# A change to a kernel

A Trainium2 kernel in Tile. Each change is traced through the code before it is run; then its result is given, and at the end why.

## The inputs

From the reference program:

~~~python
kernel_name = 'mk_conv_preact_d4_conv_nchw192_6d5073'
~~~

The reference program's inputs, by name, type and shape:

~~~text
x: float32 [2, 192, 96, 96]
L0_conv_w_reduce: float32 [180, 192]
L0_conv_b_reduce: float32 [180]
L0_conv_w_offset: float32 [360, 180]
L0_conv_b_offset: float32 [360]
L0_conv_w_dcnw: float32 [180, 180, 3, 3]
L0_conv_b_dcnw: float32 [180]
L0_conv_w_dcnh: float32 [180, 180, 3, 3]
L0_conv_b_dcnh: float32 [180]
L0_conv_w_expand: float32 [192, 180]
L0_conv_b_expand: float32 [192]
L0_conv_w_attn: float32 [2, 180]
L0_conv_b_attn: float32 [2]
L1_conv_merge_w: float32 [192, 192, 1, 1]
L1_conv_merge_b: float32 [192]
L2_conv_Wk: float32 [192, 192]
L2_conv_Wv: float32 [192, 192]
L2_conv_Wr: float32 [192, 192]
L2_conv_Wo: float32 [192, 192]
L2_conv_ln_g: float32 [192]
L2_conv_ln_b: float32 [192]
L2_conv_w_decay: float32 [192]
L2_conv_u: float32 [192]
L3_conv_W_in: float32 [768, 192]
L3_conv_conv_w: float32 [384, 1, 4]
L3_conv_conv_b: float32 [384]
L3_conv_W_x: float32 [44, 384]
L3_conv_W_dt: float32 [384, 12]
L3_conv_b_dt: float32 [384]
L3_conv_A_log: float32 [384, 16]
L3_conv_D: float32 [384]
L3_conv_W_out: float32 [192, 384]
~~~

## The kernel

This version passes the check below. Parts that the changes do not touch are left out, as marked.

~~~python
from contextlib import ExitStack
import concourse.bass as bass
from concourse import mybir
from concourse.masks import make_identity
F32 = mybir.dt.float32
I32 = mybir.dt.int32
AF = mybir.ActivationFunctionType
ALU = mybir.AluOpType
AX = mybir.AxisListType
PSUM = bass.MemoryType.PSUM
DRAM = bass.MemoryType.DRAM
B, C, H, W = 2, 192, 96, 96
HW = H * W
P = 128
CH = 96
CM, MH = 180, 90
G, CG, KK = 10, 18, 9
NS = 2 * G * KK
PITCH = 106
FRAME = 4
CW = 194
QW = 98
REACH = 2
PS = 4
WS = PS + 2 * REACH
WN = WS * WS
MIDDLE = (WS - 1) / 2
LT = P
TILES = ((8, 16), (4, 32), (32, 4))
STRIPS = 12
NT = STRIPS * 6 + 3 + 4
# ... lines 32 to 37 stand in the diff
N512 = HW // 512
KCH = -(-G * KK * CG // P)
EPS = 1e-5
DI, NST, DTR = 384, 16, 12
ND = DI // P
def rows_of(ap, n):
    return bass.AP(ap.tensor, ap.offset, [[0, n], [1, ap.size()]])
def halves(ap):
    return ap.rearrange("(k p) t -> p k t", k=2)
class Net:
    def __init__(self, tc, ctx, ins):
        self.tc, self.nc, self.ins = tc, tc.nc, ins
        nc = self.nc
        self.const = ctx.enter_context(tc.tile_pool(name="const", bufs=1))
        self.dram = ctx.enter_context(tc.tile_pool(name="dram", bufs=1, space=DRAM))
# ... lines 53 to 57 left out
    def load(self, name, shape, src=None, pool=None):
        t = (pool or self.const).tile(shape, F32, name=f"sb_{name}")
        self.nc.sync.dma_start(out=t, in_=self.ins[name] if src is None else src)
# ... lines 61 to 65 left out
    def gn(self, layer, b, stats):
# ... lines 67 to 69 left out
        with tc.tile_pool(name=f"gn{layer}{b}", bufs=1) as sm, tc.tile_pool(
# ... lines 71 to 95 left out
    def stats_of(self, src, b, stats):
        nc, tc = self.nc, self.tc
        with tc.tile_pool(name=f"st{b}", bufs=4 - 2 * b) as sb:
            for n in range(0, N512, 3):
                xt = sb.tile([CH, 2, 3 * 512], F32, name="xt")
# ... lines 101 to 107 left out
    def layer0(self, x, out):
        nc, tc, ins = self.nc, self.tc, self.ins
        new = [self.new_stats(1, b) for b in range(B)]
        with ExitStack() as ctx:
            wp = ctx.enter_context(tc.tile_pool(name="w0", bufs=1))
            xp_d, o_d, f_d, u_d, top = [], [], [], [], []
            for b in range(B):
                xp_d.append(self.dram.tile([PITCH, PITCH, CW], F32, name=f"xp_d{b}"))
                o_d.append(self.dram.tile([OB + HW + OA, 2 * NS], F32, name=f"o_d{b}"))
                f_d.append(self.dram.tile([2, CM, HW], F32, name=f"f_d{b}"))
                u_d.append(self.dram.tile([NT * LT, 2 * NS], F32, name=f"u_d{b}"))
                top.append(wp.tile([P, 8], F32, name=f"top{b}"))
# ... lines 120 to 122 left out
            with tc.tile_pool(name="wn0", bufs=1) as wn:
                first = self.new_stats(0, 0)
# ... lines 125 to 128 left out
                with tc.tile_pool(name="r0", bufs=4) as sb, tc.tile_pool(
                    name="r0p", bufs=6, space=PSUM
                ) as ps:
                    con = self.near_constants(wn, at_d)
# ... lines 133 to 144 left out
                with tc.tile_pool(name="r1", bufs=2) as sb:
# ... lines 146 to 165 left out
    def reduce_constants(self, wn, xp_d, o_d):
# ... lines 167 to 169 left out
        with tc.tile_pool(name="wr0", bufs=1) as wr, tc.tile_pool(
            name="wrp0", bufs=2, space=PSUM
        ) as ps:
# ... lines 173 to 222 left out
            for b in range(B):
                for lo, hi in ((0, F), (F + H, PITCH)):
                    rows = xp_d[b][lo:hi].rearrange("y x c -> (y x c)")
# ... lines 226 to 245 left out
    def reduce0(self, x, gn, wall, bias, xp_d, o_d, sb, ps, name, queue):
        nc = self.nc
        cut = (CM + 2 * NS) // 2
        def load(p0):
            xt = sb.tile([CH, 2, P], F32, name="xt")
            nc.sync.dma_start(out=xt, in_=halves(x)[:, :, p0 : p0 + P])
            return xt
        xt = load(0)
        for p0 in range(0, HW, P):
# ... lines 255 to 257 left out
            if p0 + P < HW:
                xt = load(p0 + P)
# ... lines 260 to 300 left out
        at = (first + (a - 1) * W - 1) * 2 * NS + 3 * a * c
# ... lines 302 to 306 left out
    def near_constants(self, wn, at_d):
        nc, tc, ins = self.nc, self.tc, self.ins
        con = {}
        base = wn.tile([P, len(TILES), 2, NS], F32, name="base")
        with tc.tile_pool(name="pl0", bufs=1) as tmp:
            lane = tmp.tile([P, 1], F32, name="lane")
# ... lines 313 to 322 left out
            def count(out, v, step, n):
# ... lines 324 to 328 left out
            at = tmp.tile([P, len(TILES), 4], F32, name="at")
            inner = tmp.tile([P, 2], F32, name="inner")
            whole = tmp.tile([P, 1], F32, name="whole")
            for kind, (rows, columns) in enumerate(TILES):
# ... lines 333 to 337 left out
                for a, (v, n) in enumerate(((row, rows), (column, columns))):
                    first = at[:, kind, 2 * a + 1 : 2 * a + 2]
# ... lines 340 to 366 left out
            for kind, (t0, n) in enumerate(((0, nt), (nt, 3), (nt + 3, 4))):
                for a in range(2):
                    nc.vector.tensor_tensor(
                        where[:, t0 : t0 + n, 2 * a : 2 * a + 2],
                        at[:, kind, 2 * a : 2 * a + 2].unsqueeze(1).to_broadcast([P, n, 2]),
                        corner[:, a, t0 : t0 + n].unsqueeze(2).to_broadcast([P, n, 2]),
# ... lines 373 to 375 left out
        con["base"] = base
        step = wn.tile([P, WS], F32, name="step")
        for w in range(WS):
            nc.vector.memset(step[:, w : w + 1], float(w))
        con["step"] = step
        num = wn.tile([P, NS], F32, name="num")
        ramp(num, [[1, NS]], 1)
        con["num"] = num
        numt = wn.tile([P, NT], F32, name="numt")
        ramp(numt, [[256, NT]], 0)
        con["numt"] = numt
        ones = wn.tile([P, 1], F32, name="ones")
        nc.vector.memset(ones, 1.0)
        con["ones"] = ones
        mid = wn.tile([P, 1], F32, name="mid")
        nc.vector.memset(mid, -MIDDLE)
        con["mid"] = mid
        one = wn.tile([1, P], F32, name="one")
# ... lines 394 to 410 stand in the diff
        for cv in range(2):
            for c in range(0, CM, CO):
                for half in range(2):
                    lo, hi = max(c, half * MH), min(c + CO, half * MH + MH)
                    if lo < hi:
                        nc.gpsimd.dma_start(
                            out=bo[cv * CO + lo - c : cv * CO + hi - c, c // CO : c // CO + 1],
                            in_=ins["b_dcn"][lo - half * MH : hi - half * MH, cv, half : half + 1],
                        )
        con["bo"] = bo
        return con
    def near0(self, b, xp_d, o_d, u_d, f_d, sums, far, top, con, aside=None):
        nc, tc = self.nc, self.tc
        with ExitStack() as ctx:
            sb = ctx.enter_context(tc.tile_pool(name=f"n0{b}", bufs=2))
# ... lines 426 to 432 stand in the diff
            tot = s1.tile([P, NO, STRIPS + 1], F32, name="tot")
            lst = s1.tile([P, NT, 8], F32, name="lst")
            origin = FRAME - REACH
            def positions(kind, tile, y0, x0):
                rows, columns = TILES[kind]
                raw = sb.tile([P, 2 * NS], F32, name="raw")
                if y0 + rows > H + PS:
                    rows = PS
                    nc.gpsimd.memset(raw, 0.0)
                nc.sync.dma_start(
                    out=raw[: rows * columns],
                    in_=bass.AP(
                        o_d.tensor,
                        o_d.offset + (OB + y0 * W + x0) * 2 * NS,
                        [[2 * NS * W, rows], [2 * NS, columns], [1, 2 * NS]],
                    ),
                )
                yield
                u = s4.tile([P, 2, NS], F32, name="u")
                nc.vector.tensor_tensor(
                    u.rearrange("p a (s t e) -> p t (a s) e", t=KK, e=2),
                    raw.rearrange("p (t s e) -> p t s e", t=KK, e=2),
                    con["base"][:, kind].rearrange("p a (s t e) -> p t (a s) e", t=KK, e=2),
                    ALU.add,
                )
                nc.sync.dma_start(
                    out=u_d[tile * LT : (tile + 1) * LT], in_=u.rearrange("p a s -> p (a s)")
                )
                yield u
                away = s1.tile([P, 2, NS], F32, name="away")
                nc.scalar.activation(away, u, AF.Abs, bias=con["mid"])
                yield
                out = s1.tile([P, NS], F32, name="out")
                nc.vector.tensor_tensor(out, away[:, 0], away[:, 1], ALU.max)
                nc.vector.scalar_tensor_tensor(
                    out, out, MIDDLE, con["num"], ALU.is_gt, ALU.mult
# ... lines 469 to 486 left out
            def windows(corners):
                xw = sb.tile([P, 8, XW], F32, name="xw")
                for i, (y, x) in enumerate(corners):
                    y, x = y + origin, x + origin
                    for e in range(2):
                        nc.gpsimd.dma_start(
                            out=xw[e * WN : (e + 1) * WN, i],
                            in_=xp_d[y : y + WS, x : x + WS, e * CM // 2 : e * CM // 2 + XW],
                        )
                return xw
            def products(h, g):
# ... lines 498 to 501 left out
                nc.vector.tensor_tensor(
                    sp.rearrange("p s (y x) -> p s y x", x=WS),
                    hy.unsqueeze(3).to_broadcast([P, n, WS, WS]),
                    hx.unsqueeze(2).to_broadcast([P, n, WS, WS]),
# ... lines 506 to 508 left out
            def turn(sp):
                n = 2 * KK
                st = ss.tile([P, n, LT], F32, name="st")
                for i, q0 in enumerate(range(0, n, 4)):
                    m = min(4, n - q0)
                    pt = pst.tile([P, 512], F32, name="pt").rearrange("p (s w) -> p s w", w=LT)
# ... lines 515 to 518 left out
                            self.ident,
                        )
                    if i % 2:
                        nc.vector.tensor_copy(st[:, q0 : q0 + m], pt[:, :m])
                    else:
                        nc.scalar.copy(st[:, q0 : q0 + m], pt[:, :m])
                return st
# ... lines 526 to 544 stand in the diff
                        pvs = [pst.tile([P, 512], F32, name="pt") for e in range(2)]
                    for h in range(nh):
                        win, r0, c0, nr, ncol, _, _ = patches[4 * h + i]
                        w = n * nr * ncol
                        for q in range(2):
                            pair, s0 = (q, 0) if l < 2 else (0, q * KK)
                            g = 2 * l + pair
                            lane = h * 64 + q * 32
                            for e in range(2):
                                nc.tensor.matmul(
                                    pvs[e][lane : lane + 32, j * w : (j + 1) * w],
                                    xw[e * WN : (e + 1) * WN, win, g * CG : g * CG + 32],
                                    sts[pair][e * WN : (e + 1) * WN].rearrange(
                                        "p s (r c) -> p s r c", c=TILES[kind][1]
                                    )[:, s0 : s0 + n, r0 : r0 + nr, c0 : c0 + ncol],
                                    start=True,
                                    stop=True,
                                    tile_position=(e * WN, lane),
                                )
                    if j + 1 < together:
# ... lines 565 to 630 stand in the diff
                r0, n = lo - first, hi - lo
                nc.vector.tensor_tensor(
                    fa[:, :, r0 : r0 + n, W:],
                    fa[:, :, r0 : r0 + n, W:],
                    ed[:, :, lo + 2 : hi + 2],
                    ALU.add,
                )
                rows = fa[:, :, r0 : r0 + n, 2 : 2 + W]
                nc.vector.tensor_reduce(tot[:, :, i], rows, AX.XY, ALU.add)
                for c in range(NO):
                    f = sb.tile([P, 8 * W], F32, name="f")
                    nc.gpsimd.tensor_scalar(
                        f[:, : n * W].rearrange("p (y x) -> p y x", x=W),
                        rows[:, c],
                        con["bo"][:, c : c + 1],
# ... lines 646 to 648 left out
                    for cv in range(2):
                        m = min(CO, CM - c * CO)
                        nc.gpsimd.dma_start(
                            out=f_d[cv, c * CO : c * CO + m, lo * W : hi * W],
                            in_=f[cv * CO : cv * CO + m, : n * W],
                        )
# ... lines 655 to 660 stand in the diff
                rows, columns = TILES[kind]
                for e in range(4 if kind == 2 else 3):
# ... lines 663 to 668 stand in the diff
                            (a, r, c, min(4, H + 2 - y), min(4, W + 2 - x), r, c)
                        )
                        corners.append((y - 1, x - 1))
                    size = (
                        min(rows, H + 2 - corners[0][0] - 1),
                        min(columns, W + 2 - corners[0][1] - 1),
                    )
                    tiles.append(
                        ((6 * i + 3 * j + e, nt + e, nt + 3 + e)[kind], corners, size, patches)
                    )
                return tiles
            def finish(kind, i, j, pf):
                if kind == 2:
                    nc.vector.tensor_copy(ed, pf)
                else:
                    ny, nx = pf.shape[2:]
                    to = fa[:, :, :ny, 48 * j : 48 * j + nx]
                    nc.vector.tensor_tensor(to, to, pf, ALU.add)
                if kind == 1 or j:
# ... lines 688 to 697 left out
            ctx.enter_context(
# ... lines 699 to 706 left out
            xws, us, hs, sps = {}, {}, {}, []
# ... lines 708 to 732 left out
            sts = {0: [turn(sps[0]), turn(sps[1])]}
            make(3)
            turned = 2
            conv, pf = iter(()), None
            def convolved(n, main, more):
                nonlocal pf
                (kind, i, j), e, tile = work[n]
                if e == 0:
                    ny, nx = ((8, 48), (2, 96), (H + 2, 2))[kind]
                    pf = psf.tile([P, NO, 512], F32, name="pf")[:, :, : (ny + 2) * (nx + 2)]
                    pf = pf.rearrange("p c (y x) -> p c y x", x=nx + 2)
                last = n + 1 == len(work) or work[n + 1][1] == 0
                for _ in convolve(pf, main, more, kind, e, split(kind, *tile[2:]), e == 0, last):
                    yield
                if last:
                    finish(kind, i, j, pf)
            for k, (n, l) in enumerate(stages):
                chunk, e, tile = work[n]
                size, patches = tile[2:]
                kind = chunk[0]
                if l == 0:
                    if n + 1 < len(work):
                        xws[n + 1] = windows(work[n + 1][2][1])
# ... lines 756 to 761 left out
                    hat = hatted(k + 3)
                    hs[k + 3] = next(hat)
                two = k + 1 < len(stages) and stages[k + 1][1] < 2
                if k + 1 < len(stages):
                    sts[k + 1] = [turn(sps[turned])]
                    turned += 1
# ... lines 768 to 784 stand in the diff
                if l == 1:
                    next(steps, None)
                    next(steps, None)
                if two:
                    sts[k + 1].append(turn(sps[turned]))
                    turned += 1
# ... lines 791 to 794 left out
                if l == 2:
                    next(where, None)
                    next(conv, None)
                    conv = convolved(n, main, more)
            for _ in conv:
                pass
            total = s1.tile([P, NO], F32, name="total")
            nc.vector.tensor_reduce(total, tot, AX.X, ALU.add)
            nc.vector.scalar_tensor_tensor(
                total, con["bo"], float(HW), total, ALU.mult, ALU.add
            )
            for c in range(NO):
                for cv in range(2):
                    m = min(CO, CM - c * CO)
                    nc.sync.dma_start(
                        out=sums[cv, c * CO : c * CO + m].unsqueeze(1),
                        in_=total[cv * CO : cv * CO + m, c : c + 1],
                    )
            more = s1.tile([P, 2], F32, name="more")
            nc.vector.tensor_reduce(
                more[:, 0:1], lst[:, :, 7:8].rearrange("p n o -> p (n o)"), AX.X, ALU.max
# ... lines 816 to 819 left out
            nc.vector.tensor_tensor(
                lst, lst, con["numt"].unsqueeze(2).to_broadcast([P, NT, 8]), ALU.add
# ... lines 822 to 836 left out
            nc.tensor.matmul(pm[:, 0:1], con["one"], m2, start=True, stop=True)
# ... lines 838 to 840 left out
    def far0(self, b, xp_d, o_d, f_d, sums_d):
        nc, tc, ins = self.nc, self.tc, self.ins
        S = G * KK
        with ExitStack() as ctx:
            wp = ctx.enter_context(tc.tile_pool(name=f"w0f{b}", bufs=1))
            sb = ctx.enter_context(tc.tile_pool(name=f"d0{b}", bufs=1))
            pst = ctx.enter_context(tc.tile_pool(name=f"d0t{b}", bufs=2, space=PSUM))
            psf = ctx.enter_context(tc.tile_pool(name=f"d0f{b}", bufs=2, space=PSUM))
# ... lines 849 to 853 left out
            wd = wp.tile([P, 2, KCH, CM], F32, name="wd")
            full = (KCH - 1) * P
            for cv in range(2):
                src = ins["w_dcn"][cv]
# ... lines 858 to 886 left out
            with tc.For_i(0, HW // P, 1) as ti:
# ... lines 888 to 896 left out
                place = sb.tile([P, 2, 1], F32, name="place")
# ... lines 898 to 927 left out
                wt = sb.tile([P, 2, 2, NS], F32, name="wt")
# ... lines 929 to 959 left out
                    val = sb.tile([P, S, CG], F32, name="val")
# ... lines 961 to 974 left out
                    pf = psf.tile([MH, 2, P], F32, name="pf")
# ... lines 976 to 989 left out
                    part = sb.tile([MH, 2, 1], F32, name="part")
# ... lines 991 to 1006 left out
        def new(shape=(), dt=F32):
# ... lines 1008 to 1032 left out
        def split(x, by):
            q = floor(scalar(x, 0.5, ALU.add, 1.0 / by, ALU.mult))
            return q, plus(q, -by, x)
# ... lines 1036 to 1048 left out
        lane = sm.tile([P, 1], F32, name="lane")
# ... lines 1050 to 1059 left out
        cv, rest = split(rest, 2 * KK)
        tap, odd = split(rest, 2)
        ky, kx = split(tap, 3)
# ... lines 1063 to 1066 left out
        first = plus(row, 2 * NS, s)
# ... lines 1068 to 1077 left out
        low = floor(pos)
        part = [None, both(pos, low, ALU.subtract)]
        part[0] = scalar(part[1], -1.0, ALU.mult, 1.0, ALU.add)
        spot, weight, inside, at = None, [], [], []
# ... lines 1082 to 1157 left out
    def expand0(self, b, x, out, f_d, sums, few, wex, bex, wat, bat, new):
        nc, tc = self.nc, self.tc
        T = 512
        with tc.tile_pool(name=f"e0{b}", bufs=3) as sb, tc.tile_pool(
            name=f"e0s{b}", bufs=1
        ) as sm, tc.tile_pool(name=f"e0p{b}", bufs=4, space=PSUM) as ps, tc.tile_pool(
            name=f"e0q{b}", bufs=1, space=PSUM
        ) as pa:
# ... lines 1166 to 1203 left out
            at = sm.tile([P, 2], F32, name="at")
# ... lines 1205 to 1208 left out
            extra = sm.tile([P, FEW, C], F32, name="extra")
# ... lines 1210 to 1231 left out
            for n in range(HW // T):
# ... lines 1233 to 1239 left out
                xt = sb.tile([CH, 2, T], F32, name="xt")
# ... lines 1241 to 1276 left out
    def layer1(self, x, out, stats):
        nc, tc = self.nc, self.tc
        R = 16
        T = R * W
        new = [self.new_stats(2, b) for b in range(B)]
        gns = [self.gn(1, b, stats[b]) for b in range(B)]
        with tc.tile_pool(name="w1", bufs=1) as wp, tc.tile_pool(
            name="l1", bufs=2
        ) as sb, tc.tile_pool(name="l1p", bufs=4, space=PSUM) as ps:
            wm = self.load_halves("w_merge", C, wp)
            bm = self.load("b_merge", [CH, 2], pool=wp)
            for b in range(B):
                for r in range(0, H, R):
                    lo, hi = max(r - 1, 0), min(r + R + 1, H)
                    i0, n = lo - (r - 1), hi - lo
                    xt = sb.tile([CH, 2, R + 2, W], F32, name="xt")
# ... lines 1293 to 1356 left out
    def layer2(self, x, out, stats):
        nc, tc, ins = self.nc, self.tc, self.ins
        T = 512
        NC = HW // T
        HP = P // 2
        FAR = 60.0
        new = [self.new_stats(3, b) for b in range(B)]
        gns = [self.gn(2, b, stats[b]) for b in range(B)]
        with ExitStack() as ctx:
            wp = ctx.enter_context(tc.tile_pool(name="w2", bufs=1))
            sb = ctx.enter_context(tc.tile_pool(name="l2", bufs=2))
            s3 = ctx.enter_context(tc.tile_pool(name="l2s", bufs=3))
# ... lines 1369 to 1374 stand in the diff
            pr = ctx.enter_context(tc.tile_pool(name="l2r", bufs=1, space=PSUM))
            pm = ctx.enter_context(tc.tile_pool(name="l2m", bufs=2, space=PSUM))
            plain = {n: self.load_halves(f"w_{n}", C, wp) for n in "kvr"}
            def packed(name):
                t = wp.tile([P, 2], F32, name=f"p_{name}")
                src = ins[name]
                nc.sync.dma_start(out=t[:CH, 0:1], in_=src[:, 0:1])
                nc.sync.dma_start(out=t[CH:, 0:1], in_=src[: P - CH, 1:2])
                for e in range(2):
                    nc.sync.dma_start(out=t[e * HP : (e + 1) * HP, 1:2], in_=src[P - CH :, 1:2])
# ... lines 1385 to 1389 left out
            nu = wp.tile([P, 2], F32, name="nu")
            nc.vector.tensor_scalar(nu, u, -1.0, None, ALU.mult)
# ... lines 1392 to 1401 left out
            def parts(g):
                if g < 2:
                    return [(slice(0, P), g)]
                return [(slice(e * HP, (e + 1) * HP), e) for e in range(2)]
            def center_one(g, h):
                pt = pm.tile([P, T], F32, name="pm")
                n = h(g)[0].shape[-1]
                for i in range(2):
                    for to, b in parts(g):
                        at, k = (slice(0, P), b) if i == 0 else (slice(b * HP, (b + 1) * HP), 2)
                        nc.tensor.matmul(
# ... lines 1413 to 1417 left out
                            tile_position=(at.start, to.start),
# ... lines 1419 to 1448 left out
            def project(pe, g, weight, rhs):
                for to, b in parts(g):
                    cols = slice(0, P) if g < 2 else slice(P, C)
                    for k in range(2):
                        nc.tensor.matmul(
# ... lines 1454 to 1458 left out
                            tile_position=(0, to.start),
# ... lines 1460 to 1479 left out
            ctx.enter_context(
# ... lines 1481 to 1494 left out
            got = [{} for _ in seq]
            xts = {}
            chunks = {}
            last = {}
            def load(i):
                back, c, g = seq[i]
# ... lines 1501 to 1507 stand in the diff
                back, c, g = seq[i]
                if back:
                    t = s4.tile([P, 3, T], F32, name="hv")
                    nc.sync.dma_start(out=t, in_=half_d[g, c])
                    got[i]["half"] = t
                    got[i]["v"] = t[:, 2]
# ... lines 1514 to 1534 left out
            def spans(i):
                return (slice(1, T + 1), slice(0, T)) if seq[i][0] else (slice(0, T), slice(1, T + 1))
            def carry(i):
                back, c, g = seq[i]
                opq = sb.tile([P, 3, T + 1], F32, name=f"opq{g}")
                first, end = (T, 0) if back else (0, T)
                if (back, g) in last:
                    nc.scalar.copy(opq[:, :, first], last[back, g][:, :, end])
                else:
                    nc.gpsimd.memset(opq[:, 0, first : first + 1], -1e38)
                    nc.gpsimd.memset(opq[:, 1:, first], 0.0)
                last[back, g] = opq
                got[i].update(opq=opq, first=first)
            def top(i):
                g = seq[i][2] // 2
                was, now = spans(i)
                opq, first, k = (got[i][n] for n in ("opq", "first", "k"))
                nc.vector.tensor_tensor_scan(
# ... lines 1553 to 1555 left out
                    opq[:, 0, first : first + 1],
# ... lines 1557 to 1561 left out
                got[i]["z"] = z
            def weight(i, name, pool, tile, scale, bias):
                g = seq[i][2] // 2
                t = sb.tile([P, T], F32, name="t")
                nc.scalar.activation(t, got[i]["z"], AF.Relu, bias=bias[:, g : g + 1], scale=scale)
                e = pool.tile([P, T], F32, name=tile)
# ... lines 1568 to 1580 stand in the diff
                nc.gpsimd.tensor_tensor(bv, got[i]["b"], got[i]["v"], ALU.mult)
                got[i]["bv"] = bv
            def sums(i):
                was, now = spans(i)
                opq, first, a = (got[i][n] for n in ("opq", "first", "a"))
                for j, add in ((2, got[i]["b"]), (1, got[i]["bv"])):
                    nc.vector.tensor_tensor_scan(
# ... lines 1588 to 1590 left out
                        opq[:, j, first : first + 1],
# ... lines 1592 to 1601 left out
            def own(i):
                eb, v = got[i]["eb"], got[i]["v"]
                ev = sb.tile([P, T], F32, name="ev")
                nc.gpsimd.tensor_tensor(ev, eb, v, ALU.mult)
                got[i]["ev"] = ev
            def ended(i):
                nd = got[i]["nd"]
                nc.gpsimd.tensor_tensor(nd[:, 1], nd[:, 1], got[i]["eb"], ALU.add)
# ... lines 1610 to 1613 left out
            def crossed(i):
                nd, half = got[i]["nd"], got[i]["half"]
                nc.gpsimd.tensor_tensor(half[:, 0], half[:, 0], nd[:, 1], ALU.mult)
                nc.gpsimd.tensor_tensor(nd[:, 1], nd[:, 1], half[:, 1], ALU.mult)
            def joined(i):
                nd, half = got[i]["nd"], got[i]["half"]
# ... lines 1620 to 1629 left out
            def added(i):
                nd, half = got[i]["nd"], got[i]["half"]
# ... lines 1632 to 1644 left out
            def tail(c):
# ... lines 1646 to 1653 left out
                for i in range(2):
                    for b in range(B):
                        half = slice(b * HP, (b + 1) * HP)
                        at, g = (slice(0, P), b) if i == 0 else (half, 2)
                        nc.tensor.matmul(
# ... lines 1659 to 1663 left out
                            tile_position=(at.start, half.start),
# ... lines 1665 to 1675 left out
                for b in range(B):
                    at = slice(b * HP, b * HP + 32)
                    nc.tensor.matmul(
# ... lines 1679 to 1683 left out
                        tile_position=(at.start, 0),
# ... lines 1685 to 1689 left out
                for m in range(2):
# ... lines 1691 to 1694 left out
                    for b in range(B):
                        at = slice(b * HP, (b + 1) * HP)
                        nc.tensor.matmul(
# ... lines 1698 to 1702 left out
                            tile_position=(at.start, 0),
# ... lines 1704 to 1776 left out
    def layer3(self, x, out, stats):
        nc, tc, ins = self.nc, self.tc, self.ins
        T = 512
        NC = HW // T
        NBC = 2 * NST
        NV = 4
        NQ = ND * NV
        gns = [self.gn(3, b, stats[b]) for b in range(B)]
        with ExitStack() as ctx:
            wp = ctx.enter_context(tc.tile_pool(name="w3", bufs=1))
# ... lines 1787 to 1835 left out
            with tc.tile_pool(name="l3z", bufs=1, space=PSUM) as pz:
# ... lines 1837 to 1848 left out
                    one = wp.tile([P, NV, ND, NST], F32, name="one")
# ... lines 1850 to 1890 left out
                xt = sb.tile([CH, 2, T], F32, name="xt")
# ... lines 1892 to 2204 left out
    place = np.arange(HW).reshape(-1, P).T
# ... lines 2206 to 2265 left out
~~~

## The check

Each version is built for the chip and then run in the instruction-level simulator with its race detector on. The run must end, and the outputs must be finite and agree with the reference within bounds. A version can fail by a data race, a semaphore race, a deadlock, NaN or inf, wrong values, a read of memory that it has not written, or a refusal by the build. The simulator fills memory that was never written with NaN and refuses most reads of bytes that still belong to an earlier tile. Tile gives a tile its slot at its first write; tiles of one tag take their slots in the order in which the code first writes them, while other ready work may be reordered; a deadlock over slots is found when the kernel is built.

## Change 1, to the kernel above

~~~diff
--- before.py
+++ after.py
@@ -32,6 +32,8 @@
 XW = 104
 OB, OA = 97, 291
 MAIN = 7
+REST = (G - MAIN) * CG
+HW1 = 9 * 8
 CO = 64
 NO = 3
 FEW = 4
@@ -394,17 +396,26 @@
         nc.vector.memset(one, 1.0)
         con["one"] = one
         wd = wn.tile([MAIN * CG, 2, KK, NO * CO], F32, name="wd")
-        wl = wn.tile([P, KK, NO * CO], F32, name="wl")
+        wl = wn.tile([P, 3, 3, NO * CO], F32, name="wl")
         nc.gpsimd.memset(wl, 0.0)
         nc.gpsimd.memset(wd[:, :, :, CM:], 0.0)
         for cv in range(2):
             src = ins["w_dcn"][cv].rearrange("(g t c) o -> g c t o", g=G, t=KK)
             for g in range(G):
-                at = g * CG if g < MAIN else cv * 64 + (g - MAIN) * CG
-                nc.gpsimd.dma_start(
-                    out=wd[at : at + CG, cv, :, :CM] if g < MAIN else wl[at : at + CG, :, :CM],
-                    in_=src[g],
-                )
+                if g < MAIN:
+                    at = (4 * (g // 4) + 2 * (g % 2) + g % 4 // 2) * CG
+                    nc.gpsimd.dma_start(out=wd[at : at + CG, cv, :, :CM], in_=src[g])
+                    continue
+                low = slice((g - MAIN) * CG, (g - MAIN + 1) * CG)
+                high = slice(64 + low.start, 64 + low.stop)
+                for lanes, slot, a in (
+                    ((high, 1, 0), (high, 2, 1), (low, 2, 2))
+                    if cv
+                    else ((high, 0, 0), (low, 0, 1), (low, 1, 2))
+                ):
+                    nc.gpsimd.dma_start(
+                        out=wl[lanes, slot, :, :CM], in_=src[g][:, 3 * a : 3 * a + 3]
+                    )
         con["wd"], con["wl"] = wd, wl
         bo = wn.tile([P, NO], F32, name="bo")
         nc.vector.memset(bo, 0.0)
@@ -426,7 +437,6 @@
             s1 = ctx.enter_context(tc.tile_pool(name=f"n0s{b}", bufs=1))
             ss = ctx.enter_context(tc.tile_pool(name=f"n0t{b}", bufs=3))
             s4 = ctx.enter_context(tc.tile_pool(name=f"n0u{b}", bufs=3))
-            sv = ctx.enter_context(tc.tile_pool(name=f"n0v{b}", bufs=3))
             sh = ctx.enter_context(tc.tile_pool(name=f"n0h{b}", bufs=3))
             pst = ctx.enter_context(tc.tile_pool(name=f"n0q{b}", bufs=5, space=PSUM))
             psf = ctx.enter_context(tc.tile_pool(name=f"n0f{b}", bufs=1, space=PSUM))
@@ -526,19 +536,18 @@
             def split(kind, size, patches):
                 rows, columns = size
                 n = (len(patches) + 3) // 4
-                return n, *((rows // n, columns) if kind != 1 else (rows, columns // n))
-            def sample(sts, xw, l, kind, parts, patches):
+                return n, *((rows // n, columns) if kind == 2 else (rows, columns // n))
+            def sample(sts, xw, l, kind, parts, patches, vals):
                 nh, rows, columns = parts
                 n = 2 * KK if l < 2 else KK
-                vals = []
-                for e in range(2):
-                    val = sv.tile([P, KK * LT], F32, name=f"val{e}")
-                    vals.append(
-                        val[:, : 2 * KK * rows * columns].rearrange(
-                            "p (s r c) -> p s r c", r=rows, c=columns
-                        )
-                    )
-                together = 1 if l < 2 else min(2, len(patches))
+                one = (rows + 1) * columns
+                outs = [
+                    val[:, : n * one]
+                    .rearrange("p (s w) -> p s w", w=one)[:, :, columns:]
+                    .rearrange("p s (r c) -> p s r c", c=columns)
+                    for val in vals
+                ]
+                together = 1 if l < 2 or kind < 2 else min(2, len(patches))
                 for i in range(min(4, len(patches))):
                     j = i % together
                     if j == 0:
@@ -565,66 +574,149 @@
                         continue
                     _, _, _, nr, ncol, vr, vc = patches[i + 1 - together]
                     for e in range(2):
-                        to = vals[e][: nh * 64, :n]
+                        to = outs[e][: nh * 64]
                         if kind == 2:
                             to = to[:, :, vr : vr + together * nr]
                             to = to.rearrange("p s (j r) c -> p j s (r c)", j=together)
-                        else:
-                            to = to[:, :, :, vc : vc + together * ncol]
-                            to = to.rearrange("p s r (j c) -> p j (s r) c", j=together)
+                            nc.scalar.copy(
+                                to,
+                                pvs[e][: nh * 64, : together * w].rearrange(
+                                    "p (j a b) -> p j a b", j=together, b=to.shape[3]
+                                ),
+                            )
+                            continue
                         nc.scalar.copy(
-                            to,
-                            pvs[e][: nh * 64, : together * w].rearrange(
-                                "p (j a b) -> p j a b", j=together, b=to.shape[3]
+                            to[:, :, vr : vr + nr, vc : vc + ncol],
+                            pvs[e][: nh * 64, :w].rearrange(
+                                "p (s r c) -> p s r c", r=nr, c=ncol
                             ),
                         )
-                return vals
-            def gathered(main, more, l, vals, nh):
-                for e in range(2):
-                    val = vals[e].rearrange("p s r c -> p s (r c)")
-                    for q in range(2):
-                        g = 4 * l + (2 * q if l < 2 else 0) + e
+            def gathered(main, more, n, l, vals, parts):
+                nh, rows, columns = parts
+                one = (rows + 1) * columns
+                size = KK * one
+                far_m, far_l = far_d[n % 2]
+                def stored(tile, *shape):
+                    names = "abcdefg"[: len(shape)]
+                    count = 1
+                    for m in shape:
+                        count *= m
+                    return tile[:count].rearrange(
+                        f"({' '.join(names)}) -> {' '.join(names)}",
+                        **dict(zip(names, shape)),
+                    )
+                if l < 2:
+                    to = stored(far_m, nh, 8, 32, 2 * size)
+                    for e in range(2):
+                        q = 4 * l + 2 * e
+                        nc.sync.dma_start(
+                            out=to[:, q : q + 2].rearrange("h q c n -> h (q c) n"),
+                            in_=vals[e][: nh * 64, : 2 * size],
+                        )
+                    if l == 0:
+                        return
+                    for h in range(nh):
+                        nc.sync.dma_start(out=main[:, h], in_=to[h, :MAIN, :CG])
+                    lanes = slice(0, CG)
+                else:
+                    to = stored(far_l, 2, nh, 2, 32, size)
+                    for e in range(2):
+                        nc.sync.dma_start(
+                            out=to[e].rearrange("h q c n -> (h q c) n"),
+                            in_=vals[e][: nh * 64, :size],
+                        )
+                    lanes = slice(CG, REST)
+                third = 3 * one
+                for cv in range(2):
+                    for high in range(2):
+                        first, last = ((1, 3), (0, 1), (2, 3), (0, 2))[2 * cv + high]
+                        slot = (0, 0, 2, 1)[2 * cv + high]
+                        w = (last - first) * third
+                        s0 = first * third + (0 if high else columns)
+                        into = more[64 * high + lanes.start : 64 * high + lanes.stop]
+                        into = into[:, :, slot * third : slot * third + w]
+                        if l < 2:
+                            s0 += cv * size
+                            nc.sync.dma_start(
+                                out=into,
+                                in_=bass.AP(
+                                    to.tensor,
+                                    to[0, MAIN].offset + s0,
+                                    [[2 * size, CG], [8 * 32 * 2 * size, nh], [1, w]],
+                                ),
+                            )
+                            continue
                         for h in range(nh):
-                            from_ = slice(h * 64 + q * 32, h * 64 + q * 32 + CG)
-                            if g < MAIN:
-                                nc.sync.dma_start(
-                                    out=main[g * CG : (g + 1) * CG, h], in_=val[from_]
-                                )
-                                continue
-                            for cv in range(2) if l < 2 else (q,):
-                                lane = cv * 64 + (g - MAIN) * CG
-                                s0 = cv * KK if l < 2 else 0
-                                nc.sync.dma_start(
-                                    out=more[lane : lane + CG, h], in_=val[from_, s0 : s0 + KK]
-                                )
+                            nc.sync.dma_start(
+                                out=into[:, h],
+                                in_=bass.AP(
+                                    to.tensor,
+                                    to[0, h, cv].offset + s0,
+                                    [[nh * 64 * size, 2], [size, CG], [1, w]],
+                                ),
+                            )
             def convolve(pf, main, more, kind, e, parts, first, last):
                 nh, rows, columns = parts
+                one = (rows + 1) * columns
                 todo = [(m, t) for m in range(NO) for t in range(KK)]
-                cut = len(todo) // 2
-                for l, part in ((0, todo[:cut]), (0, todo[cut:]), (1, todo)):
+                half = len(todo) // 2
+                def place(cv, m, ky, kx, h, extra):
+                    y, x = ((ky, 16 * e + kx), (ky, 32 * e + kx), (32 * e + ky, kx))[kind]
+                    to = pf[cv * CO : (cv + 1) * CO, m]
+                    if kind < 2:
+                        to = to[:, y : y + rows + extra, x : x + nh * columns]
+                        return to.rearrange("p r (h c) -> p h r c", h=nh)
+                    if h is None:
+                        to = to[:, y : y + nh * rows, x : x + columns]
+                        return to.rearrange("p (h r) c -> p h r c", h=nh)
+                    y += h * rows
+                    return to[:, y : y + rows + extra, x : x + columns].unsqueeze(1)
+                def blocks(ap, first, count):
+                    return ap[:, :, first * columns : (first + count) * columns].rearrange(
+                        "p h (r c) -> p h r c", c=columns
+                    )
+                for part in (todo[:half], todo[half:]):
                     for m, t in part:
-                        ky, kx = 2 - t // 3, 2 - t % 3
-                        y, x = ((ky, 16 * e + kx), (ky, 32 * e + kx), (32 * e + ky, kx))[kind]
                         for cv in range(2):
-                            at = slice(cv * 64, cv * 64 + (G - MAIN) * CG) if l else slice(0, MAIN * CG)
-                            wt = con["wl"][at, t] if l else con["wd"][:, cv, t]
-                            if kind == 1:
-                                to = pf[cv * CO : (cv + 1) * CO, m, y : y + rows, x : x + nh * columns]
-                                to = to.rearrange("p r (h c) -> p h r c", h=nh)
-                            else:
-                                to = pf[cv * CO : (cv + 1) * CO, m, y : y + nh * rows, x : x + columns]
-                                to = to.rearrange("p (h r) c -> p h r c", h=nh)
-                            took = more[at, :, t] if l else main[:, :, cv * KK + t]
+                            took = main[:, :, (cv * KK + t) * one : (cv * KK + t + 1) * one]
                             nc.tensor.matmul(
-                                to,
-                                wt[:, m * CO : (m + 1) * CO],
-                                took.rearrange("p h (r c) -> p h r c", c=columns),
-                                start=first and l == 0 and t == 0,
-                                stop=last and l == 1 and t == KK - 1,
+                                place(cv, m, 2 - t // 3, 2 - t % 3, None, 0),
+                                con["wd"][:, cv, t, m * CO : (m + 1) * CO],
+                                blocks(took, 1, rows),
+                                start=first and t == 0,
+                                stop=False,
                                 skip_group_check=True,
-                                tile_position=(at.start, cv * CO),
+                                tile_position=(0, cv * CO),
                             )
                     yield
+                for alone in range(2):
+                    for m in range(NO):
+                        for t in range(3):
+                            for h in range(nh) if kind == 2 and not alone else (None,):
+                                for cv in range(2):
+                                    at = 64 * cv * alone
+                                    lanes = slice(at, at + REST if alone else 64 + REST)
+                                    slot = 1 if alone else 2 * cv
+                                    took = more[lanes, :, (3 * slot + t) * one :][:, :, :one]
+                                    if h is not None:
+                                        took = took[:, h : h + 1]
+                                    nc.tensor.matmul(
+                                        place(
+                                            cv,
+                                            m,
+                                            2 * cv if alone else 1 - cv,
+                                            2 - t,
+                                            h,
+                                            1 - alone,
+                                        ),
+                                        con["wl"][lanes, slot, t, m * CO : (m + 1) * CO],
+                                        blocks(took, cv * alone, rows + 1 - alone),
+                                        start=False,
+                                        stop=last and alone == 1 and t == 2,
+                                        skip_group_check=True,
+                                        tile_position=(at, cv * CO),
+                                    )
+                yield
             def done(i, fa, ed):
                 first = 8 * i - 2
                 lo, hi = max(first, 0), min(first + 8, H)
@@ -655,6 +747,21 @@
             fa = s1.tile([P, 3, 10, W + 4], F32, name="fa")
             nc.gpsimd.memset(fa, 0.0)
             ed = s1.tile([P, 3, H + 4, 4], F32, name="ed")
+            roles = [
+                [
+                    s1.tile([P, (2 if l < 2 else 1) * KK * HW1], F32, name=f"val{l}{e}")
+                    for e in range(2)
+                ]
+                for l in range(3)
+            ]
+            shapes = [None] * 3
+            far_d = [
+                (
+                    self.dram.tile([2 * 8 * 32 * 2 * KK * HW1], F32, name=f"far_m{b}{i}"),
+                    self.dram.tile([2 * 2 * 2 * 32 * KK * HW1], F32, name=f"far_l{b}{i}"),
+                )
+                for i in range(2)
+            ]
             nt = STRIPS * 6
             def plan(kind, i, j):
                 tiles = []
@@ -663,6 +770,8 @@
                     patches, corners = [], []
                     for a in range(8 if kind < 2 or e < 3 else 1):
                         r, c = a // (columns // 4) * 4, a % (columns // 4) * 4
+                        if kind == 0:
+                            r, c = a % 4 // 2 * 4, (a // 4 * 2 + a % 2) * 4
                         y = (8 * i, W, 32 * e)[kind] + r
                         x = (48 * j + 16 * e, 32 * e, W)[kind] + c
                         patches.append(
@@ -768,17 +877,21 @@
                     if l == 2:
                         next(where, None)
                     make(turned + 1)
+                parts = split(kind, size, patches)
+                one = (parts[1] + 1) * parts[2]
                 if l == 0:
-                    main = sb.tile([MAIN * CG, 2 * KK * LT], F32, name="main")
-                    more = sb.tile([P, KK * LT], F32, name="more")
-                    parts = split(kind, size, patches)
-                    half = parts[1] * parts[2]
+                    main = sb.tile([MAIN * CG, 2 * 2 * KK * HW1], F32, name="main")
+                    more = sb.tile([P, 2 * KK * HW1], F32, name="more")
                     main, more = (
-                        v[:, : parts[0] * m * half].rearrange("p (h s n) -> p h s n", s=m, n=half)
+                        v[:, : parts[0] * m * one].rearrange("p (h n) -> p h n", h=parts[0])
                         for v, m in ((main, 2 * KK), (more, KK))
                     )
-                vals = sample(sts.pop(k), xws[n], l, kind, parts, patches)
-                gathered(main, more, l, vals, parts[0])
+                if shapes[l] != (kind, parts):
+                    shapes[l] = (kind, parts)
+                    for val in roles[l]:
+                        nc.gpsimd.memset(val, 0.0)
+                sample(sts.pop(k), xws[n], l, kind, parts, patches, roles[l])
+                gathered(main, more, n, l, roles[l], parts)
                 next(hat, None)
                 next(hat, None)
                 next(conv, None)
@@ -1369,6 +1482,7 @@
             s4 = ctx.enter_context(tc.tile_pool(name="l2t", bufs=4))
             s1 = ctx.enter_context(tc.tile_pool(name="l2o", bufs=1))
             sy = ctx.enter_context(tc.tile_pool(name="l2y", bufs=2))
+            sx = ctx.enter_context(tc.tile_pool(name="l2x", bufs=3))
             pk = ctx.enter_context(tc.tile_pool(name="l2k", bufs=2, space=PSUM))
             pv = ctx.enter_context(tc.tile_pool(name="l2v", bufs=1, space=PSUM))
             pa = ctx.enter_context(tc.tile_pool(name="l2a", bufs=2, space=PSUM))
@@ -1501,7 +1615,7 @@
                 if g == 0:
                     xts[back, c] = []
                     for b in range(B):
-                        xt = sb.tile([CH, 2, T], F32, name=f"xt{b}")
+                        xt = sx.tile([CH, 2, T], F32, name=f"xt{b}")
                         nc.sync.dma_start(out=xt, in_=halves(x[b])[:, :, c * T : (c + 1) * T])
                         xts[back, c].append(xt)
             def load_half(i):
@@ -1568,13 +1682,13 @@
                 nc.scalar.activation(e, t, AF.Exp, scale=-1.0)
                 got[i][name] = e
             def weighted(i):
+                weight(i, "b", sb, "b2", -1.0, w)
                 if seq[i][0]:
-                    weight(i, "b", sb, "b2", -1.0, w)
+                    weight(i, "eb", sb, "eb", -1.0, nu)
                     weight(i, "a", pa, "e", 1.0, ew)
                 else:
-                    weight(i, "b", sb, "b2", -1.0, w)
                     weight(i, "a", pm, "pm", 1.0, ew)
-                weight(i, "eb", sb, "eb", -1.0, nu)
+                    weight(i, "eb", sb, "eb", -1.0, nu)
                 weight(i, "ea", pa, "e", 1.0, u)
             def times_v(i):
                 bv = sb.tile([P, T], F32, name="bv")
~~~

### Trace

**Step 1. Hunks in order.**
- Constants: `REST` = 3·18 = 54 and `HW1` = 72.
- `wl` becomes [128, 3, 3, 192], the same bytes. `wd` rows are permuted and the `wl` rows are spread over lane halves and slots.
- Pool `sv` is removed.
- `split` now cuts kind 0 by columns. `sample` writes into given `vals` with one extra leading row per tap.
- `gathered` goes through DRAM tiles `far_m` and `far_l`, then into `main` and `more`.
- `convolve`: the remainder uses wide contractions (`alone=0`) and narrow ones (`alone=1`).
- `roles`, `shapes` and `far_d` are added, and patches of kind 0 are reordered.
- The stage loop allocates larger `main` and `more`, and memsets `val` when the shape changes.
- layer2: `xt0`/`xt1` move to a pool with three buffers, and `eb` is computed earlier on the forward pass.

**Step 2. Does `one` fit `HW1`?**
- Kind 0: size (8,16), 8 patches, parts (2,8,8), one = 9·8 = 72.
- Kind 1: y = 96 gives rows min(4, 98−95−1) = 2, columns 32, parts (2,2,16), one = 48. The nominal four rows would give 80, but `size` clips them.
- Kind 2: parts (2,16,2), one = 34. At e=3 there is one patch, parts (1,2,2), one = 6.

So `val[:, : n * one]` needs at most 18·72 = 1296, which is the allocation. For l=2 it is 648, also equal.

**Step 3. Patch order for kind 0.** `a % 4 // 2 * 4, (a // 4 * 2 + a % 2) * 4` gives a=0..3 at (0,0),(0,4),(4,0),(4,4), and a=4..7 the same rows at columns 8 and 12. `patches[4 * h + i]` therefore makes h the column half, matching columns = 8. The PSUM chunk is 18·16 = 288 ≤ 512 floats. The copy target has three free dimensions, as does its source. This agrees.

**Step 4. Is the group permutation consistent?** The stage gives group 4l+2q+e. The store puts it at 4l+2e+q. The weight row is `(4 * (g // 4) + 2 * (g % 2) + g % 4 // 2) * CG`: g=5 (l=1,q=0,e=1) gives 6 and g=6 gives 5. Group 7 lands at position 7, read by `to[0, MAIN]`. Consistent.

**Step 5. Does the shifted DRAM read run out?** For low lanes `s0 = first * third + columns`. With last=3 the run ends at size+columns. At cv=1 and l=1 that enters the next channel's leading row, which is zero by the memset and by `[:, :, columns:]`. Channel 17 is followed by channel 18, and all 32 lanes per pair are stored. For l=2 channel 18 exists too. In bounds and written. The DRAM tiles alternate on `n % 2`. Their accesses carry the tile's own tensor, the form the `o_d` read already has.

**Step 6. Which partitions of `more` are written?** `into = more[64 * high + lanes.start : 64 * high + lanes.stop]`, with `lanes = slice(0, CG)` at l=1 and `slice(CG, REST)` at l=2.
- Low half: 0..17, then 18..53.
- High half: 64..81, then 82..117.

Slots: cv=0 low takes thirds 1–2 into slots 0–1, cv=0 high takes third 0 into slot 0, cv=1 low takes third 2 into slot 2, and cv=1 high takes thirds 0–1 into slots 1–2. The weight slots match: `((high, 0, 0), (low, 0, 1), (low, 1, 2))` and `((high, 1, 0), (high, 2, 1), (low, 2, 2))`. Every slot of the two 54-lane bands is filled. Partitions 54..63 receive nothing.

**Step 7. Who reads partitions 54..63?** In `convolve`, for alone=0, `at` = 0 and `lanes = slice(at, at + REST if alone else 64 + REST)` is slice(0, 118). The moving operand is `more[lanes, :, (3 * slot + t) * one :][:, :, :one]`. On the first trip (m=0, t=0, cv=0) it reads partitions 0..117, 54..63 included. Every trip with alone=0 does the same. The weights there are zero from `nc.gpsimd.memset(wl, 0.0)`, but that initialises only the stationary side.

Could `more` have been initialised? The allocation reads `more = sb.tile([P, 2 * KK * HW1], F32, name="more")`, followed only by a view. The new memset loop covers `for val in roles[l]`, never `more`. The removed convolve read `slice(cv * 64, cv * 64 + (G - MAIN) * CG)`, which is 0..53 and 64..117, so it did not cross the gap. Lines 791 to 794 of the old code are not shown. Nothing printed suggests they fill this tile.

Each tile of tag `more` leaves the band unwritten, so rotation between two slots never supplies it. The bytes there are NaN fill or belong to tiles of earlier closed pools. Zero times NaN would still be NaN in PSUM, so zero weights do not rescue the sum.

**Step 8. PSUM targets.** For alone=0 and cv=0, `1 - cv` = 1 with rows+1 = 9 covers rows 1..9 of 10. For cv=1 it covers rows 0..8. Width reaches 34+16 = 50 at e=2, kx=2, inside 50. For kind 2 the h loop places single blocks, the last at y = 64+1+16 and 17 rows, ending at 98 of 100. Starts come with t=0 of the main part on both `cv` column halves, so the later accumulating writes are sound.

**Step 9. Space.** In near0, `sv` frees 2·3·4608 = 27648 B. `roles` takes 4·5184 + 2·2592 = 25920 B, and `main` and `more` grow by 2304 and 1152. Net +1728 B. layer2 grows by 8192 B. Neither total can be formed from the printed lines.

**Step 10. Other changes.** `convolve` still yields three times. In layer2 the forward order becomes b, eb, a, ea. Tag `eb` belongs to `sb` and is written before the `pm` tile, and no wait in printed lines runs the other way.

**Step 11. Weighing.** Layout, permutation and shifts hold. The wide contraction over 118 partitions reads ten that no printed line writes, in the first remainder matmul on every schedule. The expected first report is that read. NaN in the output is the same fault seen later. An unseen space limit is only possible.

Verdict before the run: it reads memory that it has not written, or goes out of bounds (chance of passing: 7 in 100).

### Result

The version read memory that it had not written, or went out of bounds.

~~~text
RuntimeError: Attempt to read data for sbuf tensor more_2307 (id: 320) accessed memory that's partially uninitialized
~~~

## Trying a fix

Step 7 found this fault. The message's `more_2307` is a tile of tag `more`; 2307 and 320 are its name suffix and id. The `alone=0` matmuls read partitions 0..117, while the loads fill 0..53 and 64..117. Zeros must reach 54..63 in every new tile.

~~~diff
--- before.py
+++ after.py
@@ -883,4 +883,5 @@
                     main = sb.tile([MAIN * CG, 2 * 2 * KK * HW1], F32, name="main")
                     more = sb.tile([P, 2 * KK * HW1], F32, name="more")
+                    nc.gpsimd.memset(more[32:64], 0.0)
                     main, more = (
                         v[:, : parts[0] * m * one].rearrange("p (h n) -> p h n", h=parts[0])
~~~

The memset writes partitions 32..63 in full; later loads overwrite 32..53 and leave zeros in 54..63, against zero rows of `wl`. Program order puts it before those loads. It takes the tile's slot at `l == 0` instead of `l == 1`, likely after the convolution two tiles back was emitted. No space is added. A second fault hidden in the DRAM passage or in values remains possible but seems less likely than a pass. Chance of passing: 80 in 100.

The patched version passed the check.

The patched version passed, which confirms that zeroing `more[32:64]` closes the gap; it was not run on a chip. The patch cures the fault and keeps the merged contraction. The `l == 2` loads into partitions 18..53 write bytes that the memset wrote, so they come after it; the `l == 1` loads into 0..17 and the high-band loads touch none of its bytes. "Zeros must reach 54..63" is too strict: the `wl` rows there are zero, so finite values would do. The forecast's "likely" on convolution order rests on left-out lines.

## Why change 1 failed

The check's rule decides: a read of unwritten bytes as a matmul's moving operand is refused, whatever weights they meet. Zeroed `wl` rows initialise the stationary operand alone. Before the change the two bands were read by separate matmuls, with `at = slice(cv * 64, cv * 64 + (G - MAIN) * CG)`, and no read crossed the gap.

On a chip, stale finite bytes times zero weights add nothing. A NaN or infinity pattern left there would be expected to spoil the sum. This was not run, so harm is unsettled.

The trace in hindsight. The forecast of the failure was right, and step 7 decided it. It leaned in passing on unshown lines 791 to 794; the message settles that they do not fill the tile.

Step 8 is false in "the last at y = 64+1+16 and 17 rows, ending at 98 of 100". For kind 2 the last tile is e=3 with parts (1,2,2). It starts at 96+1 = 97 and takes 3 rows, ending at 100 of 100, still in bounds.

Steps 1 and 10 name the wrong pass in layer2. The early `weight(i, "eb", ...)` stands in the branch `if seq[i][0]:`, which is the backward pass (`back, c, g = seq[i]`). There the order becomes b, eb, a, ea, with a in the `pa` tile `e`. The forward order stays b, a, eb, ea, so `eb` is still written after the `pm` tile.

The 1728 B and 8192 B of step 9 recount correctly. Whether the totals that it could not form fit is settled: they do, since the simulator ran both versions and the patch adds no space.

To carry over. When several matmuls over separate partition bands are merged into one wider contraction, check that every partition of the moving operand is written, gaps included. Zeros in the stationary operand do not initialise it.
